# A change to a kernel

A Trainium2 kernel in raw Bass. Each change is traced through the code before it is run; then its result is given, and at the end why.

## The inputs

From the reference program:

~~~python
kernel_name = 'mk_decoder_preln_d4_seqx_r4_610c40'
~~~

The reference program's inputs, by name, type and shape:

~~~text
x: float32 [8, 256, 256]
ctx_1024: float32 [8, 256, 256]
mask_Bx1xSxS2_ik0: int32 [8, 1, 256, 256]
mask_Bx1xS2_ik0: int32 [8, 1, 256]
mask_BxS2_bk1: bool [8, 256]
L0_attn_in_proj_w: float32 [4864, 256]
L0_attn_in_proj_b: float32 [4864]
L0_attn_conv_w: float32 [2304, 4]
L0_attn_dt_bias: float32 [32]
L0_attn_A_log: float32 [32]
L0_attn_L: float32 [32, 15]
L0_attn_D: float32 [32]
L0_attn_norm_w: float32 [2048]
L0_attn_out_proj_w: float32 [256, 2048]
L0_attn_out_proj_b: float32 [256]
L0_xattn_Wq: float32 [256, 256]
L0_xattn_bq: float32 [256]
L0_xattn_Wk: float32 [256, 256]
L0_xattn_bk: float32 [256]
L0_xattn_Wv: float32 [256, 256]
L0_xattn_bv: float32 [256]
L0_xattn_Wo: float32 [256, 256]
L0_xattn_bo: float32 [256]
L0_ffn_gate_w: float32 [8, 256]
L0_ffn_gate_b: float32 [8]
L0_ffn_w1: float32 [8, 256, 256]
L0_ffn_b1: float32 [8, 256]
L0_ffn_w3: float32 [8, 256, 256]
L0_ffn_b3: float32 [8, 256]
L0_ffn_w2: float32 [8, 256, 256]
L0_ffn_b2: float32 [8, 256]
L0_ffn_ws1: float32 [512, 256]
L0_ffn_bs1: float32 [512]
L0_ffn_ws3: float32 [512, 256]
L0_ffn_bs3: float32 [512]
L0_ffn_ws2: float32 [256, 512]
L0_ffn_bs2: float32 [256]
L1_attn_Wq: float32 [256, 256]
L1_attn_Wk: float32 [256, 256]
L1_attn_Wv: float32 [256, 256]
L1_attn_Wo: float32 [256, 256]
L1_attn_bo: float32 [256]
L1_attn_w: float32 [16]
L1_attn_v: float32 [16]
L1_xattn_Wv: float32 [256, 256]
L1_xattn_Wk: float32 [256, 256]
L1_xattn_Wq: float32 [256, 256]
L1_xattn_Wo: float32 [256, 256]
L1_xattn_bo: float32 [256]
L1_ffn_w_gate: float32 [768, 256]
L1_ffn_w_up: float32 [768, 256]
L1_ffn_w_down: float32 [256, 768]
L2_attn_A: float32 [64]
L2_attn_B: float32 [64, 256]
L2_attn_C: float32 [256, 64]
L2_attn_D: float32 [256]
L2_attn_log_dt: float32 [256]
L2_ffn_switch_w: float32 [256, 8]
L2_ffn_switch_b: float32 [8]
L2_ffn_w1: float32 [8, 256, 1024]
L2_ffn_b1: float32 [8, 1024]
L2_ffn_w2: float32 [8, 1024, 256]
L2_ffn_b2: float32 [8, 256]
L3_attn_Wq: float32 [256, 256]
L3_attn_bq: float32 [256]
L3_attn_Wk: float32 [256, 256]
L3_attn_bk: float32 [256]
L3_attn_Wv: float32 [256, 256]
L3_attn_bv: float32 [256]
L3_attn_gamma: float32 [256]
L3_attn_beta: float32 [256]
L3_xattn_Wq: float32 [256, 512]
L3_xattn_Wkv: float32 [256, 1024]
L3_xattn_Wo: float32 [512, 256]
L3_xattn_ln_x_g: float32 [256]
L3_xattn_ln_x_b: float32 [256]
L3_xattn_ln_l_g: float32 [256]
L3_xattn_ln_l_b: float32 [256]
L3_xattn_ln_o_g: float32 [256]
L3_xattn_ln_o_b: float32 [256]
L3_ffn_gate_w: float32 [8, 256]
L3_ffn_we_gate: float32 [8, 256, 256]
L3_ffn_we_up: float32 [8, 256, 256]
L3_ffn_we_down: float32 [8, 256, 256]
L3_ffn_ws_gate: float32 [512, 256]
L3_ffn_ws_up: float32 [512, 256]
L3_ffn_ws_down: float32 [256, 512]
~~~

## The kernel

This version passes the check below. Parts that the changes do not touch are left out, as marked.

~~~python
from contextlib import ExitStack
import numpy as np
import concourse.bass as bass
from concourse import mybir
P = 128
B, T, D = 8, 256, 256
N = B * T
NT = N // P
KD = D // P
TB = T // P
BLK = 512
NBLK = N // BLK
# ... lines 13 to 19 left out
AX = mybir.AxisListType
ROWS = 4
# ... lines 22 to 35 left out
class Ring:
    def __init__(self, sig, name, bufs):
        self.filled, self.emptied, self.bufs = sig(name + "_filled"), sig(name + "_emptied"), bufs
        self.n_in = self.n_out = 0
    def claim(self, eng):
        if self.n_in >= len(self.bufs):
            eng.wait_ge(self.emptied, self.n_in - len(self.bufs) + 1)
        self.n_in += 1
        return self.bufs[(self.n_in - 1) % len(self.bufs)]
    def fill(self, ins):
        ins.then_inc(self.filled, 1)
    def take(self, eng):
        self.n_out += 1
        eng.wait_ge(self.filled, self.n_out)
        return self.bufs[(self.n_out - 1) % len(self.bufs)]
    def empty(self, ins):
        ins.then_inc(self.emptied, 1)
# ... lines 53 to 59 left out
class Core:
    def __init__(self, nc, ctx, dram):
# ... lines 62 to 66 left out
        self.xT = sb("x_feat", [P, KD, N])
        self.ident = sb("ident", [P, P])
        self.banks = [ctx.enter_context(nc.psum_tensor(f"bank{i}", [P, BLK], F32)) for i in range(8)]
# ... lines 70 to 72 left out
        nc, sig = self.nc, Signals(self.nc, tag)
# ... lines 74 to 89 left out
    sig = Signals(nc, tag)
# ... lines 91 to 110 left out
    sig = Signals(nc, tag)
# ... lines 112 to 172 left out
def mixture(c, tag, n_routed, n_shared, M, gated, top, biases, renorm=False, capacity=None, parts=1, per_turn=2):
# ... lines 174 to 179 left out
    with ExitStack() as stack:
# ... lines 181 to 348 left out
        sig = Signals(nc, tag + "_ex")
        steps = [(i, n) for i in range(per_turn) for n in range(NBLK)]
        passes = ((0, 0), (0, 1), (1, 0))
        def turn(group, more):
            n_split = per_turn if more else per_turn - 1
            with nc.Block() as block:
# ... lines 355 to 400 left out
                def _(act):
                    if biases:
                        act.wait_ge(sig("bias_t"), 1)
                    for s, (i, n) in enumerate(steps):
                        for m in range(M):
                            q = s * M + m
                            if q >= 2:
                                act.wait_ge(lin_ring.emptied if gated else sig("hl"), q - 1)
                            bank = up_ring.take(act)
                            up_ring.empty(nc.scalar.activation((silu if gated else h)[q % 2][:], bank[:], act_fn,
                                                               bias=bias_t[:, 0, i, m:m + 1] if biases else 0.0))
# ... lines 412 to 426 left out
                def _(dve):
                    if biases:
                        nc.vector.tensor_copy(bias_t[:], b_all[:, :, bass.ts(group, per_turn), :]).then_inc(sig("bias_t"), 1)
                        dve.wait_ge(sig("bias_t"), 1)
                    nc.vector.tensor_copy(comb_t[:], comb[:, bass.ts(group, per_turn), :]).then_inc(sig("comb_t"), 1)
                    dve.wait_ge(sig("comb_t"), 1)
                    def high(s):
                        i, n = steps[s]
                        for m in range(M):
                            q = s * M + m
                            if gated:
                                dve.wait_ge(up_ring.emptied, q + 1)
# ... lines 439 to 444 left out
                                dve.wait_ge(lin_ring.emptied, q + 1)
                            else:
                                dve.wait_ge(up_ring.emptied, q + 1)
# ... lines 448 to 450 left out
                    def add_out(s):
                        i, n = steps[s]
                        for half in range(2):
                            bank = out_ring.take(dve)
                            if s and half == 0:
                                dve.wait_ge(out_ring.emptied, 2 * s)
# ... lines 457 to 478 left out
def softmax_attention(c, tag, H, rows, MQ, KT, DV, kind, scale, norm=None):
    nc, w = c.nc, c.dram
    NK, C = KT * P, H * DV
    causal = kind == "decay"
    twins = 2 if rows == 16 else 1
    DS = DV * twins
    HT = P // DS
    KC = C // P
    if causal:
        items = [(h, [(0, 0, P), (1, P, 2 * P)]) for h in range(H)]
    elif NK == T:
        items = [(h, [(0, 0, NK), (1, NK, NK)]) for h in range(H)]
    else:
        items = [(h, [(t, 0, NK)]) for h in range(H) for t in range(TB)]
    n, S = len(items), len(items[0][1])
    W = sum(nk for _, _, nk in items[0][1])
    LAG = 4 + twins
    BEHIND = LAG - 2 - causal
    with ExitStack() as stack:
        sb = c.tiles(stack, tag)
        xb = [sb(f"xb{i}", [P, KD, T]) for i in range(2)]
        cb = [sb(f"cb{i}", [P, KD, T]) for i in range(2)]
        qT = [sb(f"qT{i}", [P, MQ, T]) for i in range(2)]
        kT = [sb(f"kT{i}", [P, twins * MQ, NK]) for i in range(2)]
        v = [sb(f"v{i}", [P, KT, twins * C]) for i in range(2)]
        s_sb = [sb(f"s{i}", [P, W]) for i in range(4)]
        p_sb = [sb(f"p{i}", [P, W]) for i in range(LAG)]
        pT = [sb(f"pT{i}", [P, W]) for i in range(3)]
        nmax = [sb(f"nmax{i}", [P, n, S]) for i in range(2)]
        rsum = [sb(f"rsum{i}", [P, n, S]) for i in range(2)]
        bias = [sb(f"bias{i}", [P, TB if kind == "pairs" else 1, NK]) for i in range(2)]
# ... lines 510 to 512 left out
        cT = sb("cT", [P, KC, T])
# ... lines 514 to 529 left out
        if kind == "decay":
            rhat = sb("rhat", [P, H, 3 * P])
            dist = sb("dist", [P, 3 * P])
            future = sb("future", [P, P])
# ... lines 534 to 538 left out
        if kind == "decay":
            sig = Signals(nc, tag + "_rh")
            with nc.Block() as block:
                @block.vector
                def _(dve):
                    ch = Chain(dve, sig("dve_chain"))
                    for h in range(H):
                        nc.vector.tensor_scalar(rhat[:, h, P:], dist[:, P:], wh[:, h:h + 1], -1.0, ALU.mult, ALU.mult).then_inc(sig("minus_wr"), 1)
                    dve.wait_ge(sig("exped"), 1)
                    nc.vector.tensor_scalar(ev[:], ev[:], 1.0, scale, ALU.add, ALU.mult).then_inc(sig("numerator"), 1)
                    for h in range(H):
                        dve.wait_ge(sig("exped"), h + 2)
                        ch.link(nc.vector.tensor_scalar(rhat[:, h, P:], rhat[:, h, P:], 1.0, None, ALU.add))
                        nc.vector.reciprocal(rhat[:, h, P:], rhat[:, h, P:]).then_inc(sig("inverse"), 1)
                @block.scalar
                def _(act):
                    nc.scalar.activation(ev[:], vh[:], ACT.Exp).then_inc(sig("exped"), 1)
                    for h in range(H):
                        act.wait_ge(sig("minus_wr"), h + 1)
                        nc.scalar.activation(rhat[:, h, P:], rhat[:, h, P:], ACT.Exp, bias=vh[:, h:h + 1]).then_inc(sig("exped"), 1)
                @block.gpsimd
                def _(pool):
                    pool.wait_ge(sig("numerator"), 1)
                    for h in range(H):
                        pool.wait_ge(sig("inverse"), h + 1)
                        by = lambda k: ev[:, h:h + 1].to_broadcast([P, k])
                        nc.gpsimd.tensor_tensor(rhat[:, h, 0:P], rhat[:, h, 2 * P:], by(P), ALU.mult).then_inc(sig("first_tile"), 1)
                        pool.wait_ge(sig("first_tile"), h + 1)
                        nc.gpsimd.tensor_tensor(rhat[:, h, P:], rhat[:, h, P:], by(2 * P), ALU.mult)
            sig.clear()
            sig.close()
        if twins == 2:
            sig = Signals(nc, tag + "_z")
            with nc.Block() as block:
                @block.gpsimd
                def _(pool):
                    for v_ in v:
                        nc.gpsimd.memset(v_[:], 0.0)
            sig.clear()
            sig.close()
        sig = Signals(nc, tag)
        with nc.Fori(0, B // ROWS) as turn:
            with nc.Block() as block:
                s_ring = Ring(sig, "s", c.banks[0:3])
                t_ring = Ring(sig, "t", c.banks[3:5])
                acc = c.banks[5:7]
                out_bank = c.banks[7]
                row_of = lambda r: turn * ROWS + r
# ... lines 587 to 604 stand in the diff
                def parts(h):
                    p0 = h // twins * twins * rows
                    return p0 // P, h % twins * MQ + p0 // P, slice(p0 % P, p0 % P + twins * rows)
                @block.sync
                def _(sp):
                    for r in range(ROWS if kind != "decay" else 0):
                        if r >= 2:
                            sp.wait_ge(sig("bias"), r - 1)
                        if kind == "pairs":
                            sp.dma_start(mask[r % 2][:], w["mask_pairs"][row_of(r)]).then_inc(sig(f"mask{r % 2}"), 16)
                        if kind == "latent":
                            sp.dma_start(mask[r % 2][:, 0, :], w["mask_bool"][row_of(r)].to_broadcast([P, T])).then_inc(sig(f"mask{r % 2}"), 16)
                @block.tensor
                def _(pe):
                    def project(r):
                        pe.wait_ge(sig("sliced_x"), r + 1)
                        pe.wait_ge(sig("sliced_c"), r + 1)
                        for i in range(0, MQ, 2):
                            bank = t_ring.claim(pe)
                            for m in range(i, i + 2):
                                for k in range(KD):
                                    last = nc.tensor.matmul(bank[:, (m - i) * T:(m - i + 1) * T], wq[:, k, m * P:(m + 1) * P],
                                                            xb[r % 2][:, k, :], start=(k == 0), stop=(k == KD - 1))
                            t_ring.fill(last)
                        for i in range(0, MQ * (NK // T), 2):
                            bank = s_ring.claim(pe)
                            for j in (i, i + 1):
                                m, part = j % MQ, j // MQ
                                src = source(part * TB, r)[0]
                                for k in range(KD):
                                    last = nc.tensor.matmul(bank[:, (j - i) * T:(j - i + 1) * T], wk[:, k, m * P:(m + 1) * P],
                                                            src[:, k, :], start=(k == 0), stop=(k == KD - 1))
                            s_ring.fill(last)
                        for i in range(KT):
                            bank = t_ring.claim(pe)
                            src, j = source(i, r)
                            for k in range(KD):
# ... lines 642 to 681 stand in the diff
                        pe.wait_ge(sig("cT"), TB * (r + 1))
                        for t in range(TB):
                            for k in range(KC):
# ... lines 685 to 696 stand in the diff
                        for i in range(KT):
                            bank = t_ring.take(act)
                            for e in range(twins):
# ... lines 700 to 720 stand in the diff
                            act.wait_ge(sig("projected"), r)
# ... lines 722 to 732 stand in the diff
                        for i, (h, segs) in enumerate(items):
                            g = r * n + i
                            pool.wait_ge(sig("reciprocal"), g + 1)
                            if len({nk for _, _, nk in segs}) == 1:
                                both = p_sb[g % LAG][:].rearrange("p (e s) -> p e s", e=S)
                                last = nc.gpsimd.tensor_tensor(both, both, rsum[r % 2][:, i, :].unsqueeze(2).to_broadcast([P, S, NK]), ALU.mult)
                            else:
                                for e, (t, at, nk) in enumerate(segs):
                                    one = p_sb[g % LAG][:, at:at + nk]
                                    last = nc.gpsimd.tensor_tensor(one, one, rsum[r % 2][:, i, e:e + 1].to_broadcast([P, nk]), ALU.mult)
                            last.then_inc(sig("divided"), 1)
                @block.vector
# ... lines 745 to 753 stand in the diff
                        if kind == "pairs":
                            ch.link(vec.tensor_scalar(b_[:], m_[:], 0.0, -1.0, ALU.not_equal, ALU.add))
                            vec.tensor_scalar(b_[:], b_[:], 1e20 * scale, None, ALU.mult).then_inc(sig("bias"), 1)
                            dve.wait_ge(sig("bias"), r + 1)
                        if kind == "latent":
                            vec.memset(b_[:, :, T:NK], 0.0)
                            ch.link(vec.tensor_scalar(b_[:, :, 0:T], m_[:], 0.0, -1.0, ALU.not_equal, ALU.add))
                            vec.tensor_scalar(b_[:, :, 0:T], b_[:, :, 0:T], 3e38, None, ALU.mult).then_inc(sig("bias"), 1)
                            dve.wait_ge(sig("bias"), r + 1)
                        for i in range(0, MQ * (NK // T), 2):
                            bank = s_ring.take(dve)
                            m, part = i % MQ, i // MQ
                            feats = bank[:].rearrange("p (m t) -> p m t", m=2)
                            if twins == 1:
                                last = vec.tensor_copy(kT[r % 2][:, m:m + 2, part * T:(part + 1) * T], feats)
                            else:
                                for e in range(2):
# ... lines 771 to 823 stand in the diff
                        if r:
                            dve.wait_ge(sig("added"), r)
                        proj = out_bank[:].rearrange("p (t d) -> p t d", t=TB)
                        rowwise = lambda a: a[:].unsqueeze(1).to_broadcast([P, TB, D])
                        if kind == "latent":
                            for t in range(TB):
                                last = vec.bn_stats(stats[:, t, :], proj[:, t, :])
# ... lines 831 to 836 left out
                            ch.link(vec.reciprocal(rstd[:, :, 2], rstd[:, :, 1]))
                            for t in range(TB):
                                last = vec.tensor_scalar(y[:, t, :], proj[:, t, :], mv[:, t, 0:1], rstd[:, t, 2:3], ALU.subtract, ALU.mult)
                            last.then_inc(sig("out_read"), 1)
                            dve.wait_ge(sig("out_read"), r + 1)
                            ch.link(vec.tensor_tensor(y[:], y[:], rowwise(og), ALU.mult))
                            ch.link(vec.tensor_tensor(y[:], y[:], rowwise(ob), ALU.add))
                        else:
# ... lines 845 to 852 stand in the diff
    softmax_attention(c, "L1a", 16, 16, 2, 2, 16, "decay", 0.25)
def layer1_xattn(c):
    softmax_attention(c, "L1x", 16, 16, 2, 2, 16, "pairs", 0.25)
def layer2_xattn(c):
    nc, w = c.nc, c.dram
    normalise(c, "n2x", c.x, dstT=c.xT)
    with ExitStack() as stack:
        sb = c.tiles(stack, "L2x")
        xb, cb, v = ([sb(f"{n}{i}", [P, TB, D]) for i in range(k)] for n, k in (("xb", 3), ("cb", 2), ("v", 3)))
        mask = [sb(f"mask{i}", [P, T], I32) for i in range(2)]
        bias = [sb(f"bias{i}", [P, T]) for i in range(2)]
        scores, prob, probT = ([sb(f"{n}{i}", [P, T]) for i in range(3)] for n in ("scores", "prob", "probT"))
        nmax, rsum = sb("nmax", [P, TB * ROWS]), sb("rsum", [P, TB * ROWS])
        y = [sb(f"y{i}", [P, D]) for i in range(2)]
        sig = Signals(nc, "L2x")
        with nc.Fori(0, B // ROWS) as turn:
            with nc.Block() as block:
                s_ring = Ring(sig, "s", c.banks[0:3])
                t_ring = Ring(sig, "t", c.banks[3:5])
                o_ring = Ring(sig, "o", c.banks[5:8])
                row_of = lambda r: turn * ROWS + r
                items = [(r, t) for r in range(ROWS) for t in range(TB)]
                n = len(items)
                @block.sync
                def _(sp):
                    for r in range(ROWS):
                        if r >= 2:
                            sp.wait_ge(sig("bias"), r - 1)
                        sp.dma_start(mask[r % 2][:], w["mask_keys"][row_of(r)].to_broadcast([P, T])).then_inc(sig(f"mask{r % 2}"), 16)
                @block.tensor
                def _(pe):
                    for i in range(n + 3):
                        if i < n:
                            r, t = items[i]
                            pe.wait_ge(sig("sliced_x"), r + 1)
                            pe.wait_ge(sig("sliced_c"), r + 1)
                            bank = s_ring.claim(pe)
                            for k in range(KD):
                                last = nc.tensor.matmul(bank[:, 0:T], xb[r % 3][:, k, t * P:(t + 1) * P], cb[r % 2][:, k, :],
                                                        start=(k == 0), stop=(k == KD - 1))
                            s_ring.fill(last)
                        if 2 <= i < n + 2:
                            j = i - 2
                            bank = t_ring.claim(pe)
                            pe.wait_ge(sig("exp"), j + 1)
                            for k in range(TB):
                                last = nc.tensor.transpose(bank[:, k * P:(k + 1) * P], prob[j % 3][:, k * P:(k + 1) * P], c.ident[:])
                            t_ring.fill(last)
                        if i >= 3:
                            j = i - 3
                            bank = o_ring.claim(pe)
                            pe.wait_ge(t_ring.emptied, j + 1)
                            pe.wait_ge(sig("sliced_v"), items[j][0] + 1)
# ... lines 906 to 910 left out
                def _(act):
                    def slice_row(r):
                        if r >= 3:
                            act.wait_ge(o_ring.filled, TB * (r - 2))
                        nc.scalar.activation(xb[r % 3][:], c.xT[:, :, bass.ts(row_of(r), T)], ACT.Copy).then_inc(sig("sliced_x"), 1)
                        nc.scalar.activation(v[r % 3][:], c.ctx[:, bass.ts(row_of(r), TB), :], ACT.Copy).then_inc(sig("sliced_v"), 1)
                    slice_row(0)
                    for i in range(n + 1):
                        if i % TB == 0 and i // TB + 1 < ROWS:
                            slice_row(i // TB + 1)
                        if i < n:
                            act.wait_ge(sig("max"), i + 1)
                            nc.scalar.activation(prob[i % 3][:], scores[i % 3][:], ACT.Exp, bias=nmax[:, i:i + 1],
                                                 accum_out=rsum[:, i:i + 1]).then_inc(sig("exp"), 1)
# ... lines 925 to 931 left out
                def _(dve):
                    ch = Chain(dve, sig("dve_chain"))
                    vec = nc.vector
                    def add(i):
# ... lines 936 to 939 left out
                        dve.wait_ge(o_ring.emptied, i + 1)
                        xr = c.x[:, bass.ts(row_of(r) * TB + t, 1), :].rearrange("p a d -> p (a d)")
                        vec.tensor_tensor(xr, xr, y[i % 2][:], ALU.add).then_inc(sig("added"), 1)
                    for i, (r, t) in enumerate(items):
                        if t == 0:
                            if r >= 2:
                                dve.wait_ge(s_ring.filled, TB * (r - 1))
                            vec.tensor_copy(cb[r % 2][:], c.ctxT[:, :, bass.ts(row_of(r), T)]).then_inc(sig("sliced_c"), 1)
                            dve.wait_ge(sig(f"mask{r % 2}"), 16 * (r // 2 + 1))
                            vec.tensor_scalar(bias[r % 2][:], mask[r % 2][:], -1e9, None, ALU.mult).then_inc(sig("bias"), 1)
                            dve.wait_ge(sig("bias"), r + 1)
                        bank = s_ring.take(dve)
                        if i >= 3:
                            dve.wait_ge(sig("exp"), i - 2)
                        s_ring.empty(vec.scalar_tensor_tensor(out=scores[i % 3][:], in0=bank[:, 0:T], scalar=1.0 / 16.0, in1=bias[r % 2][:],
                                                              op0=ALU.mult, op1=ALU.add))
                        dve.wait_ge(s_ring.emptied, i + 1)
                        vec.tensor_reduce(nmax[:, i:i + 1], scores[i % 3][:], AX.X, ALU.max, negate=True).then_inc(sig("max"), 1)
# ... lines 958 to 977 left out
def layer1_ffn(c):
# ... lines 979 to 982 left out
    with ExitStack() as stack:
# ... lines 984 to 988 left out
        def scale_of(ch, vec, t, factor=None):
# ... lines 990 to 998 left out
        def quantise(ch, vec, a, t, low=True):
# ... lines 1000 to 1003 left out
        with ExitStack() as inner:
# ... lines 1005 to 1009 left out
            with nc.Block() as block:
# ... lines 1011 to 1034 left out
                def _(pool):
                    pool.wait_ge(sig("x_max"), 1)
                    nc.gpsimd.partition_all_reduce(s["x"][:, 0:1], s["x"][:, 0:1], P, bass.bass_isa.ReduceOp.max).then_inc(sig("x_all"), 1)
# ... lines 1038 to 1060 left out
        sig = Signals(nc, "L1f_u")
# ... lines 1062 to 1171 left out
        sig = Signals(nc, "L1f_d")
# ... lines 1173 to 1197 left out
def layer2_attn(c):
    nc, w = c.nc, c.dram
    L, S = 64, 64
    START = (L - 1) // 2
    PAD = L - START - 1
    W = PAD + T + START + 1
    ON_TENSOR, ON_VECTOR, ON_GPSIMD = (list(range(*r)) for r in ((0, 20), (20, 49), (49, L)))
    with ExitStack() as stack:
# ... lines 1206 to 1252 left out
        acc = sb("acc", [P, KD, B, T])
# ... lines 1254 to 1256 left out
        sig = Signals(nc, "L2a")
# ... lines 1258 to 1328 left out
def layer3_attn(c):
    nc, w = c.nc, c.dram
    H, DH = 16, 16
    with ExitStack() as stack:
# ... lines 1333 to 1349 left out
        sig = Signals(nc, "L3a")
        with nc.Fori(0, B // 2) as turn:
            with nc.Block() as block:
# ... lines 1353 to 1370 left out
                def _(pe):
                    for r in range(2):
                        xb = xb_r[r]
# ... lines 1374 to 1475 left out
def layer0_xattn(c):
    nc, w = c.nc, c.dram
    H, DH, NA, LAG = 16, 16, 4, 2
    with ExitStack() as stack:
# ... lines 1480 to 1482 left out
        causal = sb("causal", [P, 3 * P])
        ones, twin = sb("ones", [P, P]), sb("twin", [P, 2])
        xb, cb = ([sb(f"{n}{i}", [P, KD, T]) for i in range(2)] for n in ("xb", "cb"))
# ... lines 1486 to 1492 left out
        cT, y = sb("cT", [P, KD, T]), sb("y", [P, TB, D])
# ... lines 1494 to 1498 left out
        sig = Signals(nc, "L0x_z")
# ... lines 1500 to 1505 left out
        sig = Signals(nc, "L0x")
        with nc.Fori(0, B // ROWS) as turn:
            with nc.Block() as block:
                s_ring = Ring(sig, "s", c.banks[0:3])
                t_ring = Ring(sig, "t", c.banks[3:5])
                acc, out_bank = c.banks[5:7], c.banks[7]
                row_of = lambda r: turn * ROWS + r
                stages = []
# ... lines 1514 to 1516 left out
                s_at = lambda r: r * (H + 1) + 1
                @block.tensor
                def _(pe):
                    mm = nc.tensor.matmul
                    def project(r):
                        pe.wait_ge(sig("sliced"), 2 * (r + 1))
                        for ring, weights, src in ((t_ring, wq, xb[r % 2]), (s_ring, wv, cb[r % 2])):
                            bank = ring.claim(pe)
                            for m in range(KD):
                                for kd in range(KD):
                                    last = mm(bank[:, m * T:(m + 1) * T], weights[:, kd, m * P:(m + 1) * P], src[:, kd, :],
                                              start=(kd == 0), stop=(kd == KD - 1))
                            ring.fill(last)
                        bank = t_ring.claim(pe)
                        for t in range(TB):
                            for kd in range(KD):
                                last = mm(bank[:, t * D:(t + 1) * D], cb[r % 2][:, kd, t * P:(t + 1) * P], wk[:, kd, :],
                                          start=(kd == 0), stop=(kd == KD - 1))
                        t_ring.fill(last)
                    def attend(r):
                        q_, v_, k_, k2_ = q[r % 2], v[r % 2], k[r % 2], k2[r % 2]
                        pe.wait_ge(sig("q"), r + 1)
                        pe.wait_ge(s_ring.emptied, s_at(r))
                        for i in range(H + LAG):
                            if i < H:
                                bank = s_ring.claim(pe)
                                m, e, ps = i // 8, i % 2, slice(32 * (i % 8 // 2), 32 * (i % 8 // 2) + 32)
# ... lines 1544 to 1568 left out
                    def output(r):
                        if r:
                            pe.wait_ge(sig("out_read"), r)
                        pe.wait_ge(sig("cT"), TB * (r + 1))
                        for t in range(TB):
                            for kd in range(KD):
                                last = mm(out_bank[:, t * D:(t + 1) * D], cT[:, kd, t * P:(t + 1) * P], wo[:, kd, :],
                                          start=(kd == 0), stop=(kd == KD - 1))
                        last.then_inc(sig("projected"), 1)
# ... lines 1578 to 1601 left out
                def _(dve):
# ... lines 1603 to 1605 left out
                    def project(r):
                        bank = t_ring.take(dve)
                        if r:
                            dve.wait_ge(sig("q"), r)
                        for m in range(KD):
                            cols = slice(m * T, (m + 1) * T)
                            vec.tensor_scalar(eq[:, m, :], bank[:, cols], bq[:, m:m + 1], 0.0, ALU.add, ALU.min)
                            last = vec.tensor_scalar(rq[:, m, :], bank[:, cols], bq[:, m:m + 1], 0.0, ALU.add, ALU.max)
                        t_ring.empty(last)
                        dve.wait_ge(t_ring.emptied, t_ring.n_out)
                        vec.sem_inc(sig("q_raw"), 1)
                        bank = s_ring.take(dve)
                        for m in range(KD):
                            for e in range(2):
                                last = vec.tensor_scalar(v[r % 2][:, e, m, :], bank[:, m * T:(m + 1) * T], bv[:, m:m + 1], twin[:, e:e + 1],
                                                         ALU.add, ALU.mult)
                        s_ring.empty(last)
                        bank = t_ring.take(dve)
                        t_ring.empty(vec.tensor_tensor(rk[:], bank[:].rearrange("p (t d) -> p t d", t=TB), wide(bk), ALU.add))
                        dve.wait_ge(t_ring.emptied, t_ring.n_out)
                        vec.sem_inc(sig("k_raw"), 1)
                        vec.tensor_scalar(ek[:], rk[:], 0.0, None, ALU.min).then_inc(sig("k_min"), 1)
                        dve.wait_ge(sig("exp"), 2 * (r + 1))
                        flat = lambda a: a[:].rearrange("p t d -> p (t d)")
                        vec.scalar_tensor_tensor(out=flat(k[r % 2]), in0=flat(rk), scalar=0.0, in1=flat(ek),
                                                 op0=ALU.max, op1=ALU.add).then_inc(sig("k"), 1)
                    def attend(r):
                        for h in range(H):
                            bank = s_ring.take(dve)
                            g = r * H + h
                            if g >= NA:
                                dve.wait_ge(sig("weighted"), g - NA + 1)
                            s_ring.empty(vec.tensor_tensor(att[g % NA][:], bank[:, 0:3 * P], causal[:], ALU.mult))
                            if h == 3:
                                bank, d = t_ring.take(dve), den[r % 2]
                                t_ring.empty(vec.tensor_tensor(d[:], q[r % 2][:], bank[:].rearrange("p (m t) -> p m t", m=KD), ALU.mult))
                                dve.wait_ge(t_ring.emptied, t_ring.n_out)
                                vec.tensor_scalar(d[:], d[:], 1e-6, None, ALU.add).then_inc(sig("den"), 1)
                                dve.wait_ge(sig("den"), r + 1)
                            if 4 <= h < 4 + KD:
                                d = den[r % 2][:, h - 4, :]
                                vec.reciprocal(d, d).then_inc(sig("inverse"), 1)
                    def output(r):
                        dve.wait_ge(sig("inverse"), KD * (r + 1))
                        dve.wait_ge(sig("weighted"), H * (r + 1))
                        for t in range(TB):
                            ts = slice(t * P, (t + 1) * P)
                            vec.tensor_tensor(cT[:, :, ts], acc[t][:, 0:D].rearrange("p (m t) -> p m t", m=KD), den[r % 2][:, :, ts],
                                              ALU.mult).then_inc(sig("cT"), 1)
                        dve.wait_ge(sig("projected"), r + 1)
                        if r:
                            dve.wait_ge(sig("added"), r)
                        vec.tensor_tensor(y[:], out_bank[:].rearrange("p (t d) -> p t d", t=TB), wide(bo), ALU.add).then_inc(sig("out_read"), 1)
                        dve.wait_ge(sig("out_read"), r + 1)
                        xr = c.x[:, bass.ts(row_of(r), TB), :]
                        vec.tensor_tensor(xr, xr, y[:], ALU.add).then_inc(sig("added"), 1)
# ... lines 1662 to 1665 left out
def layer0_attn(c):
    nc, w = c.nc, c.dram
    H, HD, DI, KC = 32, 64, 2048, 4
# ... lines 1669 to 1674 left out
    with ExitStack() as stack:
# ... lines 1676 to 1695 left out
        xb = sb("xb", [P, KD, T])
# ... lines 1697 to 1715 left out
        sig = Signals(nc, "L0a_c")
# ... lines 1717 to 1735 left out
        sig = Signals(nc, "L0a")
        with nc.Fori(0, B) as b:
            with nc.Block() as block:
# ... lines 1739 to 1747 left out
                def _(pe):
                    mm, tp = nc.tensor.matmul, nc.tensor.transpose
                    def project(p):
                        bank = ra.claim(pe)
                        for j in range(2):
                            for k in range(KD):
                                last = mm(bank[:, j * T:(j + 1) * T], wx[:, k, (2 * p + j) * P:(2 * p + j + 1) * P], xb[:, k, :],
                                          start=(k == 0), stop=(k == KD - 1))
                        ra.fill(last)
# ... lines 1757 to 1842 left out
                def _(act):
# ... lines 1844 to 1866 left out
                    for i in range(2):
                        for m in range(0, MH, 2):
                            bank = ra.take(act)
                            for j in range(2):
                                last = a(pre[:, i, m + j, :], bank[:, j * T:(j + 1) * T], ACT.Identity, bias=bd[:, i, m + j:m + j + 1],
                                         scale=lcol[:, m + j:m + j + 1] if i == 0 else 1.0)
# ... lines 1873 to 2201 left out
        sig = Signals(nc, "last")
# ... lines 2203 to 2220 left out
~~~

## The check

Each version is built for the chip and then run in the instruction-level simulator with its race detector on. The run must end, and the outputs must be finite and agree with the reference within bounds. A version can fail by a data race, a semaphore race, a deadlock, NaN or inf, wrong values, a read of memory that it has not written, or a refusal by the build. The simulator fills memory that was never written with NaN and refuses most reads of bytes that still belong to an earlier tile.

## Change 1, to the kernel above

~~~diff
--- before.py
+++ after.py
@@ -587,18 +587,14 @@
                 q_banks = MQ // 2
                 k_banks = MQ * (NK // T) // 2
                 v_banks = KT
-                stages = []
-                for r in range(ROWS):
-                    stages += [("project", r)] if r == 0 else []
-                    stages += [("attend", r)] + ([("project", r + 1)] if r + 1 < ROWS else []) + [("output", r)]
-                def counts(project, attend, output):
-                    before, at = 0, {}
-                    for stage in stages:
-                        at[stage] = before
-                        before += {"project": project, "attend": attend, "output": output}[stage[0]]
-                    return at
-                t_at = counts(q_banks + v_banks, n, 0)
-                s_at = counts(k_banks, n, 0)
+                total = ROWS * n
+                t_bufs = q_banks + v_banks
+                def t_projection(r):
+                    return max(0, r * n - LAG) + t_bufs * r
+                def t_item(g):
+                    return g + t_bufs * min(ROWS, (g + LAG) // n + 1)
+                def s_item(g):
+                    return g + k_banks * (g // n + 1)
                 def source(i, r):
                     x_, c_ = xb[r % 2], cb[r % 2]
                     return (c_, i) if kind == "pairs" else (x_, i) if kind == "decay" else ((c_, i) if i < TB else (x_, i - TB))
@@ -642,40 +638,6 @@
                                 last = nc.tensor.matmul(bank[:, 0:C], src[:, k, j * P:(j + 1) * P], wv[:, k, :],
                                                         start=(k == 0), stop=(k == KD - 1))
                             t_ring.fill(last)
-                    def attend(r):
-                        qT_, kT_, v_ = qT[r % 2], kT[r % 2], v[r % 2]
-                        pe.wait_ge(t_ring.emptied, t_at["project", r] + q_banks)
-                        pe.wait_ge(s_ring.emptied, s_at["project", r] + k_banks)
-                        for i in range(n + LAG + 1):
-                            if i < n:
-                                h, segs = items[i]
-                                m, mk, ps = parts(h)
-                                bank = s_ring.claim(pe)
-                                for t, at, nk in segs:
-                                    last = nc.tensor.matmul(bank[:, at:at + nk], qT_[ps, m, t * P:(t + 1) * P], kT_[ps, mk, 0:nk],
-                                                            start=True, stop=True)
-                                s_ring.fill(last)
-                            if LAG <= i < n + LAG:
-                                j = i - LAG
-                                bank = t_ring.claim(pe)
-                                pe.wait_ge(sig("divided"), r * n + j + 1)
-                                for b in range(W // P):
-                                    last = nc.tensor.transpose(bank[:, b * P:(b + 1) * P], p_sb[(r * n + j) % LAG][:, b * P:(b + 1) * P], c.ident[:])
-                                t_ring.fill(last)
-                            if i > LAG:
-                                j = i - LAG - 1
-                                h, segs = items[j]
-                                if j == 0 and r:
-                                    pe.wait_ge(sig("cT"), TB * r)
-                                pe.wait_ge(t_ring.emptied, t_at["attend", r] + j + 1)
-                                e, u = h % twins, h // twins
-                                rows_out, tile = slice(u % HT * DS, (u % HT + 1) * DS), u // HT
-                                for t, at, nk in segs:
-                                    for kt in range(nk // P):
-                                        last = nc.tensor.matmul(acc[t][rows_out, tile * P:(tile + 1) * P], v_[:, kt, e * C + u * DS:e * C + (u + 1) * DS],
-                                                                pT[(r * n + j) % 3][:, at + kt * P:at + (kt + 1) * P],
-                                                                start=(e == 0 and kt == 0), stop=(e == twins - 1 and kt == nk // P - 1))
-                                last.then_inc(sig("weighted"), 1)
                     def output(r):
                         if r:
                             pe.wait_ge(sig("out_read"), r)
@@ -685,12 +647,52 @@
                                 last = nc.tensor.matmul(out_bank[:, t * D:(t + 1) * D], cT[:, k, t * P:(t + 1) * P], wo[:, k, :],
                                                         start=(k == 0), stop=(k == KC - 1))
                         last.then_inc(sig("projected"), 1)
-                    for stage, r in stages:
-                        {"project": project, "attend": attend, "output": output}[stage](r)
+                    for g in range(total + LAG + 1):
+                        if g < total:
+                            r, i = divmod(g, n)
+                            if i == 0:
+                                project(r)
+                                pe.wait_ge(t_ring.emptied, t_projection(r) + q_banks)
+                                pe.wait_ge(s_ring.emptied, s_item(g))
+                            h, segs = items[i]
+                            m, mk, ps = parts(h)
+                            bank = s_ring.claim(pe)
+                            for t, at, nk in segs:
+                                last = nc.tensor.matmul(bank[:, at:at + nk], qT[r % 2][ps, m, t * P:(t + 1) * P], kT[r % 2][ps, mk, 0:nk],
+                                                        start=True, stop=True)
+                            s_ring.fill(last)
+                        if LAG <= g < total + LAG:
+                            j = g - LAG
+                            bank = t_ring.claim(pe)
+                            pe.wait_ge(sig("divided"), j + 1)
+                            for b in range(W // P):
+                                last = nc.tensor.transpose(bank[:, b * P:(b + 1) * P], p_sb[j % LAG][:, b * P:(b + 1) * P], c.ident[:])
+                            t_ring.fill(last)
+                        r, i = divmod(g - LAG - 2, n)
+                        if r >= 1 and i == 0 and r <= ROWS - 1:
+                            output(r - 1)
+                        if g > LAG:
+                            j = g - LAG - 1
+                            r, i = divmod(j, n)
+                            h, segs = items[i]
+                            if i == 0 and r:
+                                pe.wait_ge(sig("cT"), TB * r)
+                            pe.wait_ge(t_ring.emptied, t_item(j) + 1)
+                            e, u = h % twins, h // twins
+                            rows_out, tile = slice(u % HT * DS, (u % HT + 1) * DS), u // HT
+                            for t, at, nk in segs:
+                                for kt in range(nk // P):
+                                    last = nc.tensor.matmul(acc[t][rows_out, tile * P:(tile + 1) * P],
+                                                            v[r % 2][:, kt, e * C + u * DS:e * C + (u + 1) * DS],
+                                                            pT[j % 3][:, at + kt * P:at + (kt + 1) * P],
+                                                            start=(e == 0 and kt == 0), stop=(e == twins - 1 and kt == nk // P - 1))
+                            last.then_inc(sig("weighted"), 1)
+                    output(ROWS - 1)
                 @block.scalar
                 def _(act):
+                    def slice_x(r):
+                        nc.scalar.activation(xb[r % 2][:], c.xT[:, :, bass.ts(row_of(r), T)], ACT.Copy).then_inc(sig("sliced_x"), 1)
                     def project(r):
-                        nc.scalar.activation(xb[r % 2][:], c.xT[:, :, bass.ts(row_of(r), T)], ACT.Copy).then_inc(sig("sliced_x"), 1)
                         for i in range(0, MQ, 2):
                             bank = t_ring.take(act)
                             t_ring.empty(nc.scalar.activation(qT[r % 2][:, i:i + 2, :], bank[:].rearrange("p (m t) -> p m t", m=2), ACT.Copy))
@@ -700,21 +702,6 @@
                                 own = lambda a: a.rearrange("p (u e d) -> p u e d", e=twins, d=DV)[:, :, e, :]
                                 last = nc.scalar.activation(own(v[r % 2][:, i, e * C:(e + 1) * C]), own(bank[:, 0:C]), ACT.Copy)
                             t_ring.empty(last)
-                    def attend(r):
-                        for i in range(n + BEHIND):
-                            if i < n:
-                                g = r * n + i
-                                act.wait_ge(sig("max"), g + 1)
-                                for e, (t, at, nk) in enumerate(items[i][1]):
-                                    nc.scalar.activation(p_sb[g % LAG][:, at:at + nk], s_sb[g % 4][:, at:at + nk], ACT.Exp,
-                                                         bias=nmax[r % 2][:, i, e:e + 1],
-                                                         accum_out=rsum[r % 2][:, i, e:e + 1]).then_inc(sig("exp"), 1)
-                            if i >= BEHIND:
-                                g = r * n + i - BEHIND
-                                if g >= 3:
-                                    act.wait_ge(sig("weighted"), g - 2)
-                                bank = t_ring.take(act)
-                                t_ring.empty(nc.scalar.activation(pT[g % 3][:], bank[:, 0:W], ACT.Copy))
                     def output(r):
                         act.wait_ge(sig("weighted"), (r + 1) * n)
                         if r:
@@ -722,11 +709,36 @@
                         for t in range(TB):
                             nc.scalar.activation(cT[:, :, t * P:(t + 1) * P], acc[t][:, 0:C].rearrange("p (k t) -> p k t", k=KC),
                                                  ACT.Copy).then_inc(sig("cT"), 1)
+                    def root(r):
                         if kind == "latent":
                             act.wait_ge(sig("var_eps"), r + 1)
                             nc.scalar.activation(rstd[:, :, 1], rstd[:, :, 0], ACT.Sqrt).then_inc(sig("std"), 1)
-                    for stage, r in stages:
-                        {"project": project, "attend": attend, "output": output}[stage](r)
+                    slice_x(0)
+                    project(0)
+                    for g in range(total + BEHIND):
+                        r, i = divmod(g, n)
+                        if i == 2 and r + 1 < ROWS:
+                            slice_x(r + 1)
+                        if i == LAG and r and g < total:
+                            output(r - 1)
+                        if i == LAG + 2 and r and g < total:
+                            root(r - 1)
+                        if g < total:
+                            act.wait_ge(sig("max"), g + 1)
+                            for e, (t, at, nk) in enumerate(items[i][1]):
+                                nc.scalar.activation(p_sb[g % LAG][:, at:at + nk], s_sb[g % 4][:, at:at + nk], ACT.Exp,
+                                                     bias=nmax[r % 2][:, i, e:e + 1],
+                                                     accum_out=rsum[r % 2][:, i, e:e + 1]).then_inc(sig("exp"), 1)
+                        if g >= BEHIND:
+                            j = g - BEHIND
+                            if (j + LAG) % n == 0 and (j + LAG) // n < ROWS:
+                                project((j + LAG) // n)
+                            if j >= 3:
+                                act.wait_ge(sig("weighted"), j - 2)
+                            bank = t_ring.take(act)
+                            t_ring.empty(nc.scalar.activation(pT[j % 3][:], bank[:, 0:W], ACT.Copy))
+                    output(ROWS - 1)
+                    root(ROWS - 1)
                 @block.gpsimd
                 def _(pool):
                     for r in range(ROWS):
@@ -745,9 +757,10 @@
                 def _(dve):
                     ch = Chain(dve, sig("dve_chain"))
                     vec = nc.vector
-                    def project(r):
+                    def slice_c(r):
                         src = c.ctxn if kind == "latent" else c.ctxT
                         vec.tensor_copy(cb[r % 2][:], src[:, :, bass.ts(row_of(r), T)]).then_inc(sig("sliced_c"), 1)
+                    def project(r):
                         if kind != "decay":
                             dve.wait_ge(sig(f"mask{r % 2}"), 16 * (r // 2 + 1))
                         b_, m_ = bias[r % 2], mask[r % 2] if kind != "decay" else None
@@ -771,53 +784,43 @@
                                     last = vec.tensor_scalar(kT[r % 2][:, e * MQ + m:e * MQ + m + 2, part * T:(part + 1) * T], feats,
                                                              twin[:, e:e + 1], None, ALU.mult)
                             s_ring.empty(last)
-                    def attend(r):
-                        def scale_mask(i):
-                            h, g = items[i][0], r * n + i
-                            bank = s_ring.take(dve)
-                            if g >= 4:
-                                dve.wait_ge(sig("exp"), S * (g - 3))
-                            s = s_sb[g % 4]
-                            if causal:
-                                ins = vec.scalar_tensor_tensor(out=s[:], in0=bank[:, 0:W], scalar=0.0, in1=rhat[:, h, :],
-                                                               op0=ALU.max, op1=ALU.mult)
-                            else:
-                                ins = vec.scalar_tensor_tensor(out=s[:], in0=bank[:, 0:W], scalar=scale,
-                                                               in1=bias[r % 2][:].rearrange("p t s -> p (t s)"), op0=ALU.mult, op1=ALU.add)
-                            s_ring.empty(ins)
-                        def hide_future(i):
-                            dve.wait_ge(s_ring.emptied, s_at["attend", r] + i + 1)
-                            s = s_sb[(r * n + i) % 4]
-                            for at in (0, 2 * P):
-                                last = vec.tensor_tensor(s[:, at:at + P], s[:, at:at + P], future[:], ALU.add)
-                            last.then_inc(sig("hidden"), 1)
-                        def maximum(i):
-                            g = r * n + i
-                            if causal:
-                                dve.wait_ge(sig("hidden"), g + 1)
-                            else:
-                                dve.wait_ge(s_ring.emptied, s_at["attend", r] + i + 1)
-                            s, nm = s_sb[g % 4], nmax[r % 2]
-                            if causal:
-                                for e, (t, at, nk) in enumerate(items[i][1]):
-                                    last = vec.tensor_reduce(nm[:, i, e:e + 1], s[:, at:at + nk], AX.X, ALU.max, negate=True)
-                            else:
-                                last = vec.tensor_reduce(nm[:, i, :], s[:].rearrange("p (e s) -> p e s", e=S), AX.X, ALU.max, negate=True)
-                            last.then_inc(sig("max"), 1)
-                        def reciprocal(i):
-                            dve.wait_ge(sig("exp"), S * (r * n + i + 1))
-                            rs = rsum[r % 2][:, i, :]
-                            vec.reciprocal(rs, rs).then_inc(sig("reciprocal"), 1)
-                        scale_mask(0)
-                        for i in range(n + causal + 2):
-                            if i >= causal + 2:
-                                reciprocal(i - causal - 2)
-                            if i + 1 < n:
-                                scale_mask(i + 1)
-                            if causal and i < n:
-                                hide_future(i)
-                            if causal <= i < n + causal:
-                                maximum(i - causal)
+                    def scale_mask(g):
+                        r, i = divmod(g, n)
+                        bank = s_ring.take(dve)
+                        if g >= 4:
+                            dve.wait_ge(sig("exp"), S * (g - 3))
+                        s = s_sb[g % 4]
+                        if causal:
+                            ins = vec.scalar_tensor_tensor(out=s[:], in0=bank[:, 0:W], scalar=0.0, in1=rhat[:, items[i][0], :],
+                                                           op0=ALU.max, op1=ALU.mult)
+                        else:
+                            ins = vec.scalar_tensor_tensor(out=s[:], in0=bank[:, 0:W], scalar=scale,
+                                                           in1=bias[r % 2][:].rearrange("p t s -> p (t s)"), op0=ALU.mult, op1=ALU.add)
+                        s_ring.empty(ins)
+                    def hide_future(g):
+                        dve.wait_ge(s_ring.emptied, s_item(g) + 1)
+                        s = s_sb[g % 4]
+                        for at in (0, 2 * P):
+                            last = vec.tensor_tensor(s[:, at:at + P], s[:, at:at + P], future[:], ALU.add)
+                        last.then_inc(sig("hidden"), 1)
+                    def maximum(g):
+                        r, i = divmod(g, n)
+                        if causal:
+                            dve.wait_ge(sig("hidden"), g + 1)
+                        else:
+                            dve.wait_ge(s_ring.emptied, s_item(g) + 1)
+                        s, nm = s_sb[g % 4], nmax[r % 2]
+                        if causal:
+                            for e, (t, at, nk) in enumerate(items[i][1]):
+                                last = vec.tensor_reduce(nm[:, i, e:e + 1], s[:, at:at + nk], AX.X, ALU.max, negate=True)
+                        else:
+                            last = vec.tensor_reduce(nm[:, i, :], s[:].rearrange("p (e s) -> p e s", e=S), AX.X, ALU.max, negate=True)
+                        last.then_inc(sig("max"), 1)
+                    def reciprocal(g):
+                        r, i = divmod(g, n)
+                        dve.wait_ge(sig("exp"), S * (g + 1))
+                        rs = rsum[r % 2][:, i, :]
+                        vec.reciprocal(rs, rs).then_inc(sig("reciprocal"), 1)
                     def output(r):
                         xr = c.x[:, bass.ts(row_of(r), TB), :]
                         dve.wait_ge(sig("projected"), r + 1)
@@ -845,8 +848,26 @@
                             vec.tensor_tensor(y[:], proj, rowwise(bo), ALU.add).then_inc(sig("out_read"), 1)
                             dve.wait_ge(sig("out_read"), r + 1)
                         vec.tensor_tensor(xr, xr, y[:], ALU.add).then_inc(sig("added"), 1)
-                    for stage, r in stages:
-                        {"project": project, "attend": attend, "output": output}[stage](r)
+                    slice_c(0)
+                    project(0)
+                    scale_mask(0)
+                    for g in range(total + causal + 2):
+                        r, i = divmod(g, n)
+                        if i == 2 and r + 1 < ROWS:
+                            slice_c(r + 1)
+                        if i == LAG + 3 and r and g < total:
+                            output(r - 1)
+                        if g >= causal + 2:
+                            reciprocal(g - causal - 2)
+                        if g + 1 < total:
+                            if i == n - 1:
+                                project(r + 1)
+                            scale_mask(g + 1)
+                        if causal and g < total:
+                            hide_future(g)
+                        if causal <= g < total + causal:
+                            maximum(g - causal)
+                    output(ROWS - 1)
             sig.clear()
         sig.close()
 def layer1_attn(c):
~~~

### Trace

1. The hunks, in order.
 - Shared counts: `stages`, `t_at`, `s_at` become `total`, `t_projection`, `t_item`, `s_item`, indices into `t_ring` (banks 3–4) and `s_ring` (banks 0–2).
 - Tensor queue: per-row `attend` is removed; one loop over global item `g` issues project, scores, transpose of `g - LAG`, `output(r - 1)`, and the weighted sum of `g - LAG - 1` into `acc` (banks 5–6).
 - Scalar queue: `slice_x` is split off; one loop issues exps and the copies `t_ring` to `pT`, with `output` (`acc` to `cT`) at `i == LAG` and `root` at `i == LAG + 2`.
 - Vector queue: `slice_c` is split off; one loop over `g` with `output(r - 1)` at `i == LAG + 3`.
 - Gpsimd and sync code is unchanged.

2. Constants for `softmax_attention(c, "L1a", 16, 16, 2, 2, 16, "decay", 0.25)`: H = 16, rows = 16, so `twins` = 2 and `LAG` = 6; `causal` is True, so `BEHIND = LAG - 2 - causal` = 3. n = 16, S = 2, W = 384. ROWS = 4, `total` = 64. `q_banks` = 1, `k_banks` = 1, `v_banks` = 2, `t_bufs` = 3. For "pairs": LAG = 6, BEHIND = 4, W = 512.

3. Do the ring counts match issue order? On tensor, `project(r)` runs at g = 16r, ahead of transpose 16r − 6. For r = 1, the t entries before it are transposes 0..9 plus 3 of project(0), 13 in all; `t_projection(1)` = 10 + 3 = 13. `t_item(10)` = 10 + 3·min(4, 2) = 16, which is 10 transposes plus 6 projection banks. `t_item(0)` = 3. The scalar queue takes project(1) when `(j + LAG) % n == 0`, at j = 10, ahead of copy 10, which is the same order. `s_item(16)` = 16 + 2 = 18, that is 16 scores and two k banks. The counts agree.

4. Can the move of `project(1)` block? Scalar enters it at g = 13 (j = 10), after exp(13). Tensor reaches g = 16 with score 15, whose bank needs item 12 emptied; `scale_mask(12)` waits for exps through item 8. The k claim needs score 13 emptied, which asks for exp 9. The second v claim needs the q bank emptied, and scalar does that first inside its own `project`. Vector's `project(1)` sits in step 15, after `reciprocal(12)`, and exp(12) is already done. Nothing here waits on scalar beyond step 13.

5. Are the double buffers safe with rows overlapping?
 - `p_sb[g % 6]` is rewritten by exp g; scalar's copy of item g − 4 at step g − 1 took a fill issued after transpose g − 6. The Trainium skill's TensorE page says matmuls start and complete in program order, so that fill covers the older transpose.
 - `pT[j % 3]` is guarded by `act.wait_ge(sig("weighted"), j - 2)`.
 - `s_sb[g % 4]` is guarded by `S * (g - 3)`.
 - `cb[(r + 1) % 2]` is rewritten at i == 2, after vector took scores of a row whose matmuls follow `project(r - 1)` on tensor.
 - `xb` follows the v-bank takes of scalar. These orders hold.

6. Does the handover of `acc` between rows progress? Tensor: `if i == 0 and r: pe.wait_ge(sig("cT"), TB * r)`. For r = 1 that is item j = 16, at g = j + LAG + 1 = 23, and it needs cT ≥ 2. Those increments come only from scalar's `output(0)`, called by `if i == LAG and r and g < total`, so at scalar step g = 22.

7. What must scalar finish before step 22? Step 21 has i = 5: exp(21), then `j = g - BEHIND` = 18 and `bank = t_ring.take(act)` for transpose 18. Tensor issues transpose 18 at `g - LAG` = 18, so g = 24. That trip follows g = 23 on the same queue.

8. Is some slack closing this? At tensor g = 22: score 22, transpose 16, weighted sum 15 (raising weighted to 16). At g = 23: score 23, transpose 17, then `divmod(23 - 8, 16)` = (0, 15), so no `output`; then weighted sum 16 stops on cT ≥ 2. Transpose 18 is not yet issued. Scalar step 20 copied item 17, which transpose 17 satisfies; step 21 waits for item 18's fill. The take count for item 18 is `t_item(18) + 1` = 18 + 6 + 1 = 25, while fills stop at 24: transposes 0..17 make 18, plus 6 projection banks. No other instruction fills the ring. Scalar holds tensor's cT; tensor holds scalar's fill. The cycle is independent of timing.

9. Does tensor or scalar arrive there for certain? Tensor g = 23 needs score 20 emptied, and `scale_mask(20)` asks for exps through 16; transpose 17 needs `divided` 18, from `reciprocal(17)` at vector step 20, after exp 17. Its t claim needs item 15 emptied, done by scalar step 18. Everything up to the cycle runs.

10. Is "pairs" alike? BEHIND = 4: scalar step 21 copies j = 17, transposed at g = 23 ahead of the cT wait in that trip. Scalar then reaches step 22 and `output(0)`. So the cycle belongs to the causal call alone, where `BEHIND` is `LAG - 3` and not `LAG - 2`.

11. Remaining places: vector `output(0)` sits at step 25, beyond the stall. New operands are the former ones with other indices; no new allocation appears.

12. Weighing: the accesses up to the stall are ordered, and the decay layer stops in its first turn at row 1, item 0, on every schedule. The forecast is a hang between tensor's wait on cT and scalar's take of transpose 18.

Verdict before the run: it deadlocks (chance of passing: 2 in 100).

### Result

The version deadlocked.

~~~text
DeadlockException: Deadlock detected!
simulate(): machine quiescent with 24 timeline(s) still parked — deadlock:
  core 0 I-5674: parked on SemWait { wait: SyncWait { sync_type: semaphore, id: 243, ant_name: Some("L1a_cT"), wait_mode: sem_ge_imm, wait_value: Some(2), wait_reg: None }, receive_overhead_ns: 12 }
  core 0 I-6445: parked on SemWait { wait: SyncWait { sync_type: semaphore, id: 237, ant_name: Some("L1a_t_filled"), wait_mode: sem_ge_imm, wait_value: Some(25), wait_reg: None }, receive_overhead_ns: 8 }
  core 0 I-6813: parked on SemWait { wait: SyncWait { sync_type: semaphore, id: 248, ant_name: Some("L1a_reciprocal"), wait_mode: sem_ge_imm, wait_value: Some(22), wait_reg: None }, receive_overhead_ns: 35 }
[cut]
~~~

## Trying a fix

Steps 6 to 8 found this: "L1a_cT" at 2 is tensor's wait at g = 23, and "L1a_t_filled" at 25 is scalar's take of transpose 18. Scalar's `output(0)` must come before that take. The message is cut after gpsimd's downstream wait for "L1a_reciprocal" 22.

~~~diff
--- before.py
+++ after.py
@@ -720,5 +720,5 @@
                         if i == 2 and r + 1 < ROWS:
                             slice_x(r + 1)
-                        if i == LAG and r and g < total:
+                        if i == BEHIND + 2 and r and g < total:
                             output(r - 1)
                         if i == LAG + 2 and r and g < total:
~~~

In the causal layer `BEHIND + 2` is 5, so `output(0)` runs at step 21, ahead of copy 18. It needs `weighted` 16, raised at tensor g = 22, whose last sum needs only copy 15 from step 18. Tensor then passes `cT` 2 and issues transpose 18. Noncausal calls keep their step, since `BEHIND + 2` equals `LAG` there. Ring order and counts stay. The remaining risk is a fault in later rows or layers that the stall hid. Chance of passing: 86 in 100.

The patched version passed the check.

The patch cures the fault: the run passed, so neither the cycle nor another fault shows in the simulator; the patched version was not run on a chip. In the decay call exp 21 now queues behind the wait for weighted 16. "Needs only copy 15" is too narrow: trip 22 first passes `pe.wait_ge(sig("divided"), j + 1)` for transpose 16. "Must" is too strong: tensor could instead issue transpose 18 ahead of its wait for `cT` 2, which would also break this cycle.

## Why change 1 failed

The rule that decides the case is program order within each queue, read from the code: an increment behind a blocked wait cannot come. Before the change, scalar's `output(r)` ran before any copy of row r + 1 to `pT`. A chip would hang too (not run); the Trainium skill's page on debugging hangs lists unsatisfiable semaphore waits among the causes of hangs.

The trace in hindsight. The forecast was right, and steps 6 to 8 decided it. Step 9's claim that everything before the stall runs is borne out, since the queues parked exactly there. Step 10's view that "pairs" escapes agrees with the repair, which leaves that call's position unchanged. The buffer orders in step 5 beyond the stall were not reached by the failing run; the patched version, which keeps those lines, ran them cleanly in the simulator.

To carry over. When per-row loops are merged into one software pipeline, compare at each row handover the consumer's trip that waits with every wait, ring takes included, that the producer must pass first, and redo this for each lag the kinds give, here the causal call's BEHIND, smaller against its LAG.
